# A change to a kernel

A Trainium2 kernel in Tile for eight cores. Each change is traced through the code before it is run; then its result is given, and at the end why.

## The inputs

From the reference program:

~~~python
kernel_name = 'mk_conv_preact_d2_conv_nhwc768_28efdd'
~~~

The reference program's inputs, by name, type and shape, before any split over the cores:

~~~text
x: bfloat16 [4, 32, 32, 768]
L0_conv_Wqkv: bfloat16 [768, 2304]
L0_conv_Wproj: bfloat16 [768, 768]
L0_conv_bproj: bfloat16 [768]
L0_conv_rel_pos_h: bfloat16 [63, 64]
L0_conv_rel_pos_w: bfloat16 [63, 64]
L1_conv_qkv_w: bfloat16 [768, 2304]
L1_conv_qkv_b: bfloat16 [2304]
L1_conv_proj_w: bfloat16 [768, 768]
L1_conv_proj_b: bfloat16 [768]
L1_conv_rel_pos_h: bfloat16 [95, 64]
L1_conv_rel_pos_w: bfloat16 [95, 64]
~~~

## The kernel

This version passes the check below.

~~~python
import concourse.bass as bass
import concourse.tile as tile
from concourse import mybir
from concourse.libnrt import PhysicalAddress, get_dma_mask_from_physical, logical_to_physical_core_id
from concourse.kernels.custom_comms.operand import DstId, remote_transfer
BF = mybir.dt.bfloat16
HF = mybir.dt.float16
F32 = mybir.dt.float32
AF = mybir.ActivationFunctionType
OP = mybir.AluOpType
AX = mybir.AxisListType
GROUPS = [list(range(8))]
NSYNC = mybir.DependencyInfo(mybir.DependencyClass.NoSync, mybir.DependencyReason.DATA)
XW = 768 + 4
SHIFT = 30.0
LO, HI = 1e-30, 1e25
def input_shard_spec():
    return {}
def kernel(tc, ins, outs):
    nc = tc.nc
    x = ins["x"].rearrange("b h w c -> b (h w) c")
    out = outs[0].rearrange("b h w c -> b (h w) c")
    V, S, G, T, SP = nc.vector, nc.scalar, nc.gpsimd, nc.tensor, nc.sync
    pid = SP.partition_id()
    hsel = pid // 4
    gsel = pid % 4
    from contextlib import ExitStack
    es = ExitStack()
    with es:
        P = lambda name, bufs=1: es.enter_context(tc.sbuf_pool(name=name, bufs=bufs))
        cst = P("cst")
        xin = P("xin", 4)
        xtp = P("xtp", 2)
        big = P("big", 2)
        one = P("one", 1)
        pp = P("pp", 6)
        sm = P("sm", 4)
        ps_s = es.enter_context(tc.psum_pool(name="ps_s", bufs=2))
        ps_o = es.enter_context(tc.psum_pool(name="ps_o", bufs=2))
        ps_m = es.enter_context(tc.psum_pool(name="ps_m", bufs=2))
        ident = cst.tile([128, 128], BF, name="ident")
        G.memset(ident[:], 0.0)
        G.affine_select(out=ident[:], in_=ident[:], compare_op=OP.not_equal, fill=1.0,
                        base=0, pattern=[[-1, 128]], channel_multiplier=1)
        identh = cst.tile([128, 128], HF, name="identh")
        V.tensor_copy(identh[:], ident[:])
        anti = cst.tile([128, 32], BF, name="anti")
        G.memset(anti[:], 0.0)
        for b in range(4):
            sl = anti[32 * b:32 * b + 32, :]
            G.affine_select(out=sl, in_=sl, compare_op=OP.not_equal, fill=1.0,
                            base=-31, pattern=[[1, 32]], channel_multiplier=1)
        gm = cst.tile([128, 128], F32, name="gm")
        G.memset(gm[:], 0.25)
        gmv = gm[:].rearrange("p (g r) -> p g r", r=4)
        G.affine_select(out=gmv, in_=gmv, compare_op=OP.is_ge, fill=0.0, base=0,
                        pattern=[[-4, 32], [0, 4]], channel_multiplier=1)
        G.affine_select(out=gmv, in_=gmv, compare_op=OP.is_ge, fill=0.0, base=3,
                        pattern=[[4, 32], [0, 4]], channel_multiplier=-1)
        shift = cst.tile([128, 1], F32, name="shift")
        G.memset(shift[:], -SHIFT)
        rcs = cst.tile([128, 4, 24], F32, name="rcs")
        ones = cst.tile([1, 128], BF, name="ones")
        G.memset(ones[:], 1.0)
        onesc = cst.tile([128, 1], F32, name="onesc")
        G.memset(onesc[:], 1.0)
        mhalf = cst.tile([128, 1], F32, name="mhalf")
        G.memset(mhalf[:], -0.5)
        kx = [[cst.tile([128, 1024], HF, name=f"kx{b}{j}") for j in range(3)] for b in range(2)]
        vx = [[cst.tile([128, 8, 65], HF, name=f"vx{b}{j}") for j in range(3)] for b in range(2)]
        def load_x(step):
            ts = []
            for t in range(4):
                tl = xin.tile([128, 2, 768], BF, name="xtok")
                SP.dma_start(out=tl[:], in_=x[bass.ds(hsel * 2 + step, 1), t * 256:(t + 1) * 256, :]
                             .rearrange("b (a p) c -> (b p) a c", p=128))
                ts.append(tl)
            return ts
        last_pow = []
        def behind_first(m):
            if last_pow:
                tc.add_manual_dep(m.ins, last_pow[0], NSYNC, reason="behind the first normalisation")
        def load_w(layer, w):
            raw = one.tile([128, 6, 576], BF, name="wraw", tag="xs")
            wqk = cst.tile([128, 6, 3, 2, 64], BF, name=f"wqk{layer}")
            wv = cst.tile([128, 6, 192], BF, name=f"wv{layer}")
            src = w.rearrange("(p j) n -> p j n", j=6)
            for i in range(2):
                SP.dma_start(out=raw[:, :, i * 192:i * 192 + 192], in_=src[:, :, bass.ds(gsel * 192 + 768 * i, 192)])
            SP.dma_start(out=wv[:], in_=src[:, :, bass.ds(gsel * 192 + 1536, 192)])
            for h in range(3):
                for i in range(2):
                    behind_first(G.tensor_copy(wqk[:, :, h, i, :],
                                               raw[:, :, i * 192 + h * 64:i * 192 + h * 64 + 64]))
            return wqk, wv
        xts = {0: load_x(0)}
        wts0 = load_w(0, ins["L0_conv_Wqkv"])
        def load_rel(layer, rh, rw):
            rt = []
            for nm, r in (("h", rh), ("w", rw)):
                st = cst.tile([63, 64], BF, name=f"rst{layer}{nm}")
                S.dma_start(out=st[:], in_=r[0:63, :])
                tr = cst.tile([128, 64], BF, name=f"rt{layer}{nm}")
                rt.append((st, tr))
            return rt
        def make_rel(rt):
            for st, tr in rt:
                pt = ps_m.tile([128, 64], BF, name="m")
                for o in (0, 64):
                    T.transpose(pt[o:o + 64, 0:63], st[:], ident[0:63, 0:63])
                V.tensor_copy(tr[:, 0:63], pt[:, 0:63])
            return [tr for _, tr in rt]
        rt0 = load_rel(0, ins["L0_conv_rel_pos_h"], ins["L0_conv_rel_pos_w"])
        rt1 = load_rel(1, ins["L1_conv_rel_pos_h"], ins["L1_conv_rel_pos_w"])
        bp0h = cst.tile([128, 6], BF, name="bp0h")
        S.dma_start(out=bp0h[:], in_=ins["L0_conv_bproj"].rearrange("(p j) -> p j", j=6))
        def onehots(todo):
            for b, j in todo:
                base = 64 if j != 1 else 0
                kh = kx[b][j][base:base + 32, :].rearrange("p (h w) -> p h w", h=32)
                kw = kx[b][j][base + 32:base + 64, :].rearrange("p (h w) -> p h w", h=32)
                for m in (G.tensor_copy(kh, anti[base:base + 32, :].unsqueeze(2).to_broadcast([32, 32, 32])),
                          G.tensor_copy(kw, anti[base + 32:base + 64, :].unsqueeze(1).to_broadcast([32, 32, 32])),
                          G.memset(vx[b][j][:, :, 64:65], 1.0)):
                    behind_first(m)
        onehots([(0, 0)])
        bb = ins["L1_conv_qkv_b"][:]
        b1h = cst.tile([128, 3], BF, name="b1h")
        b1 = cst.tile([128, 3], F32, name="b1")
        bp0 = cst.tile([128, 6], F32, name="bp0")
        bv1 = cst.tile([128, 192], BF, name="bv1")
        bout = cst.tile([128, 768], BF, name="bout")
        bout2 = cst.tile([128, 384], BF, name="bout2")
        wp0s = []
        def load_wp0():
            wp0s[:] = [cst.tile([128, 6, 768], BF, name="wp0", tag="wp")]
            SP.dma_start(out=wp0s[0][:], in_=ins["L0_conv_Wproj"].rearrange("(c p) n -> p c n", p=128))
        xres = [[cst.tile([128, 768], BF, name=f"xres{s}{i}") for i in range(2)] for s in range(2)]
        def load_rest():
            load_wp0()
            V.tensor_copy(bp0[:], bp0h[:])
            for s in range(2):
                for i in range(2):
                    SP.dma_start(out=xres[s][i][:], in_=x[2 * i + s].rearrange("(q s p) c -> q s p c", s=8, p=16)
                                 [:, bass.ds(pid, 1), :, :])
            for i in range(2):
                SP.dma_start(out=b1h[64 * i:64 * i + 64, :],
                             in_=bb[bass.ds(gsel * 192 + 768 * i, 192)].rearrange("(h d) -> d h", h=3))
            V.tensor_copy(b1[:], b1h[:])
            SP.dma_start(out=bv1[:], in_=bb[bass.ds(gsel * 192 + 1536, 192)].unsqueeze(0).to_broadcast([128, 192]))
            SP.dma_start(out=bout[:], in_=ins["L1_conv_proj_b"][:].unsqueeze(0).to_broadcast([128, 768]))
            for n in range(2):
                SP.dma_start(out=bout2[64 * n:64 * n + 64, :], in_=ins["L1_conv_proj_b"][384 * n:384 * n + 384]
                             .unsqueeze(0).to_broadcast([64, 384]))
        def gn_coeffs(me):
            pt = ps_m.tile([128, 2], F32, name="m")
            T.matmul(pt[:], gm[:], me, start=True, stop=True)
            g = sm.tile([128, 2], F32, name="gg")
            V.tensor_copy(g[:], pt[:])
            var = sm.tile([128, 1], F32, name="gvar")
            V.scalar_tensor_tensor(var[:], g[:, 0:1], g[:, 0:1], g[:, 1:2], OP.mult, OP.subtract)
            V.tensor_scalar(var[:], var[:], -1.0, 1e-5, OP.mult, OP.add)
            rs = sm.tile([128, 2], F32, name="grs")
            last_pow.append(G.tensor_tensor(rs[:, 0:1], var[:], mhalf[:], OP.pow).ins.name)
            V.tensor_scalar(rs[:, 1:2], g[:, 0:1], rs[:, 0:1], -1.0, OP.mult, OP.mult)
            return rs
        def to_e2(ag):
            V.scalar_tensor_tensor(ag[:, 1:2], ag[:, 0:1], ag[:, 0:1], ag[:, 1:2], OP.mult, OP.add)
        def prep0(step, res, both=False):
            xT = one.tile([128, 6, 1024], BF, name="xT", tag="shr")
            st = sm.tile([128, 16, 6], F32, name="bnst")
            for t in range(8):
                pt = ps_m.tile([128, 6, 128], BF, name="m")
                tv = xts[step][t // 2][:, t % 2, :].rearrange("q (p j) -> q p j", j=6)
                for j in range(6):
                    T.transpose(pt[:, j, :], tv[:, :, j], ident[:])
                ts = slice(t * 128, t * 128 + 128)
                S.copy(xT[:, :, ts], pt[:])
                for hh in range(2):
                    V.bn_stats(st[:, 2 * t + hh, :], xT[:, 3 * hh:3 * hh + 3, ts])
                yield 700
            if both:
                pt = ps_s.tile([128, 2, 512], F32, name="s")
                for i in range(18):
                    T.matmul(pt[:, i % 2, :], ident[:], xT[:, i % 6, 0:512], start=True, stop=True)
            ag = sm.tile([128, 2], F32, name="bnag")
            V.bn_aggr(ag[:], st[:].rearrange("p a b -> p (a b)"))
            to_e2(ag)
            rs = gn_coeffs(ag[:])
            xn = xtp.tile([128, 6, 1024], HF, name="xn")
            for j in range(6):
                if both and j % 3 == 2:
                    S.activation(xn[:, j, :], xT[:, j, :], AF.Identity, bias=rs[:, 1:2], scale=rs[:, 0:1])
                else:
                    V.tensor_scalar(xn[:, j, :], xT[:, j, :], rs[:, 0:1], rs[:, 1:2], OP.mult, OP.add)
            res["xn"] = xn
            yield 0
        def prep1(xr, res):
            me8 = xr[:, :, 768:XW].bitcast(F32)
            me = sm.tile([128, 2], F32, name="me")
            V.tensor_reduce(me[:], me8.rearrange("p r k -> p k r"), axis=AX.X, op=OP.add)
            rs = gn_coeffs(me[:])
            xn = xtp.tile([128, 6, 1024], HF, name="xn")
            for j in range(6):
                V.tensor_scalar(xn[:, j, :].rearrange("p (q r s) -> p q r s", q=8, r=8),
                                xr[:, :, j * 128:(j + 1) * 128].rearrange("p r (q s) -> p q r s", q=8),
                                rs[:, 0:1], rs[:, 1:2], OP.mult, OP.add)
            res["xn"] = xn
            yield 0
        def qkv(slot, h, wts, bias, rel, res, both=False):
            wqk, wv = wts
            xn = res["xn"]
            q = big.tile([128, 1024], HF, name=f"qx{h}")
            k, v = kx[slot][h], vx[slot][h]
            base = 64 if h == 1 else 0
            rb = 64 - base
            rh, rw = rel
            def qk(hf):
                hs = slice(hf * 512, hf * 512 + 512)
                pt = ps_m.tile([128, 512], F32, name="m")
                for j in range(6):
                    T.matmul(pt[:], wqk[:, j, h, :, :].rearrange("p a d -> p (a d)"), xn[:, j, hs],
                             start=(j == 0), stop=(j == 5))
                dq, dk = q[base:base + 64, hs], k[base:base + 64, hs]
                if both and hf == 0:
                    S.copy(dq, pt[0:64, :])
                    S.activation(dk, pt[64:128, :], AF.Copy, scale=0.125)
                elif bias is None:
                    V.tensor_copy(dq, pt[0:64, :])
                    V.tensor_scalar(dk, pt[64:128, :], 0.125, None, OP.mult)
                else:
                    V.tensor_scalar(dq, pt[0:64, :], bias[0:64, h:h + 1], None, OP.add)
                    V.tensor_scalar(dk, pt[64:128, :], bias[64:128, h:h + 1], 0.125, OP.add, OP.mult)
            def rel_rows():
                pe = ps_m.tile([128, 512], F32, name="m")
                bs = slice(base, base + 64)
                for i in range(32):
                    for c in range(2):
                        o = 64 * c
                        if i < 16:
                            a = 16 * c + i
                            T.matmul(pe[o:o + 32, i * 32:i * 32 + 32], rh[bs, a:a + 32],
                                     q[bs, a * 32:a * 32 + 32], start=True, stop=True, skip_group_check=True)
                        T.matmul(pe[o + 32:o + 64, i::32], rw[bs, i:i + 32],
                                 q[bs, 512 * c + i:512 * c + 512:32], start=True, stop=True, skip_group_check=True)
                for c in range(2):
                    S.copy(q[rb:rb + 64, c * 512:c * 512 + 512], pe[64 * c:64 * c + 64, :])
            yield 0
            for hf in range(2):
                qk(hf)
                yield 1600
            pv = ps_m.tile([128, 8, 64], F32, name="m")
            first = None
            for t in range(8):
                for j in range(6):
                    m = T.matmul(pv[:, t, :], xn[:, j, t * 128:t * 128 + 128], wv[:, j, h * 64:h * 64 + 64],
                                 start=(t == 0 and j == 0), stop=(j == 5), skip_group_check=True)
                    if t == 0 and j == 0:
                        first = m
                    elif j == 0:
                        tc.add_manual_dep(m.ins, first.ins.name, NSYNC, reason="bank clear first")
                if t == 3:
                    yield 850
            if bias is None:
                S.copy(v[:, :, 0:64], pv[:])
            else:
                V.tensor_tensor(v[:, :, 0:64], pv[:], bv1[:, h * 64:h * 64 + 64].unsqueeze(1).to_broadcast([128, 8, 64]),
                                OP.add)
            yield 850
            rel_rows()
            res[h] = q
            yield 900
        WHOLE = [(0, 8)]
        HALVES = [(0, 4), (4, 4)]
        TAPER = [(0, 4), (4, 2), (6, 2)]
        ORDER = [(h, q0, 4) for h in range(3) for q0 in (0, 4)]
        ORDER_HALVES = [(h, q0, nq) for q0, nq in HALVES for h in range(3)]
        ORDER_LAST = [(0, 0, 4), (0, 4, 2), (1, 0, 4), (2, 0, 4), (1, 4, 2), (2, 4, 2), (0, 6, 2), (1, 6, 2), (2, 6, 2)]
        last_av = []
        urgents = []
        def minus_max(slot, res, head):
            mx = sm.tile([128, 8], F32, name="mx")
            nm = sm.tile([128, 8], BF, name="nm")
            for t in range(8):
                sp = ps_s.tile([128, 2, 512], F32, name="s")
                for u in range(2):
                    T.matmul(sp[:, u, :], res[head][:, t * 128:t * 128 + 128],
                             kx[slot][head][:, u * 512:u * 512 + 512], start=True, stop=True)
                V.tensor_reduce(mx[:, t:t + 1], sp[:].rearrange("p u k -> p (u k)"), axis=AX.X, op=OP.max)
            V.tensor_scalar(nm[:], mx[:], -1.0, None, OP.mult)
            sp = ps_s.tile([128, 2, 512], F32, name="s")
            for t in range(8):
                T.matmul(sp[0:1, t // 4, t % 4 * 128:t % 4 * 128 + 128], nm[:, t:t + 1], ident[:],
                         start=True, stop=True, skip_group_check=True)
            row = pp.tile([1, 1024], BF, name="nmrow", tag="pr")
            V.tensor_copy(row[:], sp[0:1, :, :].rearrange("p u k -> p (u k)"))
            return row
        def warm(n, after):
            pt = ps_s.tile([128, 2, 512], F32, name="s")
            for i in range(n):
                m = T.matmul(pt[:, i % 2, :], identh[:], kx[0][0][:, 0:512], start=True, stop=True)
                tc.add_manual_dep(m.ins, after, NSYNC, reason="in the wait")
        def behind_urgent(m):
            for p in urgents:
                tc.add_manual_dep(m.ins, p, NSYNC, reason="output first")
        def attention(slot, res, fill, order, groups, hook, idx, safe=False):
            on = [big.tile([128, 8, 192], HF, name=f"on{q0}")[:, 0:nq, :] if nq == 8 else
                  big.tile([128, nq, 192], HF, name=f"on{q0}_{nq}", tag="on4" if q0 else "on0")[:]
                  for q0, nq in groups]
            left = [3 * nq for _, nq in groups]
            units = [(h, q0, nq, k0) for h, q0, nq in order for k0 in range(0, 8, 8 // nq)]
            sps = {}
            maxes = {}
            st = dict(until=0, quota=0.0, owed=0.0)
            def scores(n):
                head, q0, nq, k0 = units[n]
                while head not in res:
                    next(fill)
                if safe and head not in maxes:
                    maxes[head] = minus_max(slot, res, head)
                sp = ps_s.tile([128, 8 // nq, nq, 128], F32, name="s")
                for u in range(8 // nq):
                    kt = k0 + u
                    m = T.matmul(sp[:, u, :, :], kx[slot][head][:, kt * 128:kt * 128 + 128],
                                 res[head][:, q0 * 128:(q0 + nq) * 128], start=True, stop=not safe)
                    if u == 0:
                        behind_urgent(m)
                    if safe:
                        T.matmul(sp[:, u, :, :], ones[:], maxes[head][:, q0 * 128:(q0 + nq) * 128],
                                 start=False, stop=True)
                sps[n] = sp
            def filler(n):
                if n < st["until"]:
                    return
                st["owed"] += st["quota"]
                while st["owed"] >= 0:
                    c = next(fill, None)
                    if c is None:
                        return
                    if isinstance(c, tuple):
                        st["until"], st["quota"] = c
                        if n < st["until"]:
                            st["owed"] = 0.0
                            return
                    else:
                        st["owed"] -= c
            scores(0)
            scores(1)
            po = first = None
            for n, (head, q0, nq, k0) in enumerate(units):
                nk = 8 // nq
                if k0 == 0:
                    po = ps_o.tile([128, 4, 65], F32, name="o")
                pr = pp.tile([128, nk, nq * 128], BF, name="pr")
                S.activation(pr[:], sps.pop(n)[:].rearrange("p u q t -> p u (q t)"), AF.Exp,
                             bias=0.0 if safe else shift[:])
                if n + 2 < 24:
                    scores(n + 2)
                filler(n)
                for u in range(nk):
                    kt = k0 + u
                    for qs in range(nq):
                        m = T.matmul(po[:, qs, :], pr[:, u, qs * 128:qs * 128 + 128], vx[slot][head][:, kt, :],
                                     start=(kt == 0 and qs == 0), stop=(kt == 7), skip_group_check=True)
                        if u == 0 and qs == 0:
                            behind_urgent(m)
                        if kt == 0:
                            if qs == 0:
                                first = m
                            else:
                                tc.add_manual_dep(m.ins, first.ins.name, NSYNC, reason="bank clear first")
                if k0 + nk == 8:
                    rc = rcs[:, idx, head * 8 + q0:head * 8 + q0 + nq].unsqueeze(2)
                    V.reciprocal(rc, po[:, 0:nq, 64:65])
                    for i, (g0, gn) in enumerate(groups):
                        if g0 <= q0 < g0 + gn:
                            V.tensor_tensor(on[i][:, q0 - g0:q0 - g0 + nq, head * 64:head * 64 + 64],
                                            po[:, 0:nq, 0:64], rc.to_broadcast([128, nq, 64]), OP.mult)
                            left[i] -= nq
                            if left[i] == 0:
                                hook(on[i], i)
            last_av[:] = [m.ins.name]
            for c in fill:
                pass
        last_a2a = []
        def a2a(src, dst, pattern):
            with tc.collective(replica_groups=GROUPS, shared_outs=[dst], sems=1) as cc:
                inc = cc.remote_dma_broadcast_einops(dst, src, remote_sem=cc.sems[0], rearrange=pattern)
                cc.wait_inc(cc.sems[0], inc, acquire=[dst])
                last_a2a[:] = [cc.last_trigger.ins.name]
        x1own = [cst.tile([128, 6, 4, 2, 32], HF, name=f"x1own{s}") for s in range(2)]
        def send0(on):
            onr = big.tile([128, 8, 192], HF, name="onr")
            a2a(on, onr[:], "R (S p) q f -> S (q p) R f")
            return onr
        def finish0(step, onr, res):
            oT = big.tile([128, 6, 4, 2, 32], HF, name="oT")
            for i in range(2):
                src = onr[:, 4 * i:4 * i + 4, :].rearrange("p r f -> p (r f)")
                pt = ps_m.tile([128, 6, 128], HF, name="m")
                for c in range(6):
                    T.transpose(pt[:, c, :], src[:, c * 128:c * 128 + 128], identh[:])
                V.tensor_copy(oT[:, :, :, i, :], pt[:].rearrange("p c (h t) -> p c h t", h=4))
                yield 500
            wpv = wp0s[0][:].rearrange("p c (q j) -> p c q j", j=6)
            for j in range(6):
                pt = ps_m.tile([128, 4, 2, 32], F32, name="m")
                for c in range(6):
                    T.matmul(pt[:], wpv[:, c, :, j], oT[:, c, :, :, :], start=(c == 0), stop=(c == 5),
                             skip_group_check=True)
                    if c == 0:
                        for i in range(2):
                            T.matmul(pt[:, :, i, :], xres[step][i][:].rearrange("q (p j) -> q p j", j=6)[:, :, j],
                                     ident[:], start=False, stop=False, skip_group_check=True)
                V.tensor_scalar(x1own[step][:, j], pt[:], bp0[:, j:j + 1], None, OP.add)
                yield 950
            xsi = one.tile([128, 8, XW], mybir.dt.uint16, name="xs", tag="xs")
            xs = xsi[:].bitcast(HF)
            for i in range(2):
                src = x1own[step][:, :, :, i, :].rearrange("p j h t -> p (j h) t")
                V.tensor_copy(xs[:, 4 * i:4 * i + 4, 0:768].rearrange("p r (a t) -> p r a t", t=32),
                              src.unsqueeze(1).to_broadcast([128, 4, 24, 32]))
                st = sm.tile([128, 2, 6], F32, name="bnst1")
                for hh in range(2):
                    V.bn_stats(st[:, hh, :], src[:, 12 * hh:12 * hh + 12, :])
                ag = sm.tile([128, 2], F32, name="bnag")
                V.bn_aggr(ag[:], st[:].rearrange("p a b -> p (a b)"))
                to_e2(ag)
                V.tensor_scalar(xs[:, 4 * i:4 * i + 4, 768:XW].bitcast(F32),
                                ag[:].unsqueeze(1).to_broadcast([128, 4, 2]), 0.125, None, OP.mult)
            xri = big.tile([128, 8, XW], mybir.dt.uint16, name="xr")
            a2a(xsi[:], xri[:], "R p S f -> S p R f")
            res["xr"] = xri[:].bitcast(HF)
            yield 0
        opened = []
        def open_joint():
            onr = big.tile([32, 8, 192], HF, name="onr2", tag="onr")
            cm = tc.collective(replica_groups=GROUPS, shared_outs=[yrs[1, 0][:], onr[:]], sems=2, stream="joint",
                               alternate_barrier_sems=True)
            cc = cm.__enter__()
            for signal in cc.barrier_signals:
                tc.add_manual_dep(signal, last_a2a[0], NSYNC, reason="exchanges of values first")
            point_to_point(cc, [(1, 0)])
            opened[:] = [(cm, cc, onr)]
        def send_joint(on):
            cm, cc, onr = opened.pop()
            inc = cc.remote_dma_broadcast_einops(onr[:], on, remote_sem=cc.sems[1], rearrange="R (S p) q f -> S (q p) R f")
            cc.wait_inc(cc.sems[1], inc, acquire=[onr[:]])
            last_a2a[:] = [cc.last_trigger.ins.name]
            cm.__exit__(None, None, None)
            return onr
        def send1(on, nq):
            onr = big.tile([16 * nq, 8, 192], HF, name=f"onr{nq}", tag="onr")
            a2a(on, onr[:], "R (S p) q f -> S (q p) R f")
            return onr
        yrs = {}
        def landing(step, q0, nq):
            pool, tag = {(0, 0): (big, "xr"), (0, 4): (big, "xr"), (1, 0): (one, "shr"),
                         (1, 4): (one, "xs"), (1, 6): (xtp, "xn")}[step, q0]
            yrs[step, q0] = pool.tile([32 * nq, 8, 768], BF, name=f"yr{step}{q0}", tag=tag)
        def to_all(*key):
            y, yr = ys[key], yrs[key]
            with tc.collective(replica_groups=GROUPS, shared_outs=[yr[:]], sems=1, stream="all") as cc:
                inc = cc.remote_dma_broadcast_einops(yr[:], y[:], remote_sem=cc.sems[0], repeat="R p c -> S p R c")
                cc.wait_inc(cc.sems[0], inc, acquire=[yr[:]])
            store(*key)
        ys = {}
        last_proj, last_y = [], []
        def behind(m, earlier):
            tc.add_manual_dep(m.ins, earlier[0], NSYNC, reason="checked behind the last projection")
        def split_mask(mask, n):
            bits = [b for b in range(mask.bit_length()) if mask >> b & 1]
            return [sum(1 << b for b in bits[i::n]) for i in range(n)]
        def to_rank0(*keys):
            lands = [yrs[k][:] for k in keys]
            with tc.collective(replica_groups=GROUPS, shared_outs=lands, sems=len(keys), stream=keys[0],
                               alternate_barrier_sems=True) as cc:
                for signal in cc.barrier_signals:
                    tc.add_manual_dep(signal, last_a2a[0], NSYNC, reason="exchanges of values first")
                point_to_point(cc, keys)
        def point_to_point(cc, keys):
            for arm in tc.SwitchCoreId([mybir.EngineType.Pool], n=256):
                rank = arm.logical % 8
                chip = [logical_to_physical_core_id(arm.logical - rank + r, arm.node_id_4, trn_type="TRN2")
                        for r in range(8)]
                pa = PhysicalAddress.from_phys(chip[0])
                for k, sem in zip(keys, cc.sems):
                    y, yr = ys[k], yrs[k][:, rank, :]
                    w, cols = yr.shape[0], y.shape[1]
                    masks = split_mask(get_dma_mask_from_physical(arm.pa.phys, chip[0]), 768 // cols)
                    cc.remote_dma_fused([remote_transfer(
                        dst_ids=[DstId(rid=pa.rid, pnc=pa.pnc)],
                        dma_engine_mask=mask, remote_sem=sem.sem, src=y[w * n:w * n + w, :],
                        dst=yr[:, cols * n:cols * n + cols]) for n, mask in enumerate(masks)])
                if rank == 0:
                    inc = sum(get_dma_mask_from_physical(p, chip[0]).bit_count() for p in chip)
                    for k, sem in zip(keys, cc.sems):
                        cc.wait_inc(sem, inc, acquire=[yrs[k][:]])
        last_store = []
        def store(step, q0):
            yr = yrs[step, q0]
            for h in range(yr.shape[0] // 64):
                for i in range(2):
                    dst = out[2 * i + step].rearrange("(q s p) c -> q p s c", s=8, p=16)
                    r = 64 * h + 32 * i
                    for q in range(2):
                        d = SP.dma_start(out=dst[q0 + 2 * h + q], in_=yr[r + 16 * q:r + 16 * q + 16, :, :])
                        for p in last_store:
                            tc.add_manual_dep(d.ins, p, NSYNC, reason="stores in the order of their arrival")
                        last_store[:] = [d.ins.name]
        def collect(*key):
            urgents[:] = []
            to_rank0(key)
            with tc.If(pid == 0):
                store(*key)
        def finish1(step, q0, nq, onr, after=None, urgent=False):
            nh, c0, w = nq // 2, q0 // 2, 32 * nq
            oT = big.tile([128, 6, w], HF, name=f"oT{nq}", tag="oT")
            pt = ps_m.tile([128, 6, nh, 2, 32], HF, name="m")
            for i in range(2):
                src = onr[:, 4 * i:4 * i + 4, :].rearrange("p r f -> p (r f)")
                for c in range(6):
                    m = T.transpose(pt[:, c, :, i, :], src[:, c * 128:c * 128 + 128], identh[0:16 * nq, 0:16 * nq])
                    if after is not None:
                        tc.add_manual_dep(m.ins, after, NSYNC, reason="fills the wait for the last values")
            V.tensor_copy(oT[:], pt[:].rearrange("p c h i t -> p c (h i t)"))
            if urgent:
                urgents[:] = [m.ins.name]
            yield 1000 if urgent else 900
            if nq == 2:
                y = ys[step, q0] = big.tile([128, 384], BF, name=f"y{nq}", tag="y")
                pt = ps_m.tile([128, 384], F32, name="m")
                for j in range(6):
                    for n in range(2):
                        T.matmul(pt[64 * n:64 * n + 64, :].rearrange("q (p j) -> q p j", j=6)[:, :, j],
                                 x1own[step][:, j, c0:c0 + nh].rearrange("p h i t -> p (h i t)"),
                                 identh[:, 64 * n:64 * n + 64], start=(j == 0), stop=False, skip_group_check=True)
                for c in range(6):
                    for n in range(2):
                        m = T.matmul(pt[64 * n:64 * n + 64, :], oT[:, c, :], wp1s[0][:, c, n * 384:n * 384 + 384],
                                     start=False, stop=(c == 5), skip_group_check=True)
                last_proj[:] = [m.ins.name]
                last_y[:] = [V.tensor_tensor(y[:], pt[:], bout2[:], OP.add).ins.name]
                yield 1600
                return
            y = ys[step, q0] = big.tile([w, 768], BF, name=f"y{nq}", tag="y")
            for n in range(2):
                pt = ps_m.tile([w, 384], F32, name="m")
                pv = pt[:].rearrange("q (p j) -> q p j", j=6)
                for j in range(6):
                    T.matmul(pv[:, :, j], x1own[step][:, j, c0:c0 + nh].rearrange("p h i t -> p (h i t)"),
                             identh[:, 64 * n:64 * n + 64], start=(j == 0), stop=False, skip_group_check=True)
                for c in range(6):
                    m = T.matmul(pt[:], oT[:, c, :], wp1s[0][:, c, n * 384:n * 384 + 384], start=False,
                                 stop=(c == 5), skip_group_check=True)
                last_proj[:] = [m.ins.name]
                if urgent:
                    urgents[:] = [m.ins.name]
                m = V.tensor_tensor(y[:, n * 384:n * 384 + 384], pt[:], bout[0:w, n * 384:n * 384 + 384], OP.add)
                last_y[:] = [m.ins.name]
                yield (0 if n else 1000) if urgent else 1600
        def run(g):
            for _ in g:
                pass
        r0, r1, r2, r3 = {}, {}, {}, {}
        got = {}
        def check_sums():
            ok = sm.tile([128, 96], F32, name="ok")
            rv = rcs[:].rearrange("p a b -> p (a b)")
            behind(V.tensor_scalar(ok[:], rv, LO, None, OP.is_ge), last_y)
            V.scalar_tensor_tensor(ok[:], rv, HI, ok[:], OP.is_le, OP.mult)
            okm = sm.tile([128, 1], F32, name="okm")
            V.tensor_reduce(okm[:], ok[:], axis=AX.X, op=OP.min)
            pt = ps_m.tile([1, 1], F32, name="m")
            behind(T.matmul(pt[:], okm[:], onesc[:], start=True, stop=True), last_proj)
            mine = sm.tile([1, 2], F32, name="mine")
            V.tensor_copy(mine[:], pt[:].to_broadcast([1, 2]))
            every = sm.tile([1, 8, 2], F32, name="every")
            with tc.collective(replica_groups=GROUPS, shared_outs=[every[:]], sems=1, stream="sums") as cc:
                for signal in cc.barrier_signals:
                    tc.add_manual_dep(signal, last_a2a[0], NSYNC, reason="exchanges of values first")
                inc = cc.remote_dma_broadcast_einops(every[:], mine[:], remote_sem=cc.sems[0],
                                                     repeat="R p f -> S p R f")
                cc.wait_inc(cc.sems[0], inc, acquire=[every[:]])
            good = sm.tile([1, 1], F32, name="good")
            V.tensor_reduce(good[:], every[:].rearrange("p r f -> p f r")[:, 0:1, :], axis=AX.X, op=OP.add)
            bad = sm.tile([1, 1], mybir.dt.int32, name="bad")
            V.tensor_scalar(bad[:], good[:], 8 * 128 - 0.5, None, OP.is_lt)
            return bad
        def safe_path():
            last_store[:] = []
            load_wp0()
            nothing = iter(())
            for step in range(2):
                r = {}
                xts[step] = load_x(step)
                run(prep0(step, r))
                for h in range(3):
                    run(qkv(step, h, wts0, None, r0["rel0"], r))
                attention(step, r, nothing, ORDER, WHOLE, hook(step, WHOLE), step, True)
            rs = [{}, {}]
            for step in range(2):
                run(finish0(step, got[step, 0], rs[step]))
                run(prep1(rs[step]["xr"], rs[step]))
            load_wp1()
            for step in range(2):
                for h in range(3):
                    run(qkv(step, h, wts1, b1, r0["rel1"], rs[step]))
                attention(step, rs[step], nothing, ORDER_HALVES, HALVES, hook(2, HALVES), 2 + step, True)
                for i in range(2):
                    landing(0, 4 * i, 4)
                    yrs[step, 4 * i] = yrs[0, 4 * i]
                    run(finish1(step, 4 * i, 4, got[2, i]))
                    to_all(step, 4 * i)
        def start():
            yield from prep0(0, r0, True)
            r0["rel0"] = make_rel(rt0)
            yield from qkv(0, 0, wts0, None, r0["rel0"], r0, True)
        def slot0():
            xts[1] = load_x(1)
            load_rest()
            r0["rel1"] = make_rel(rt1)
            yield (0, 1000)
            yield from qkv(0, 1, wts0, None, r0["rel0"], r0)
            yield from prep0(1, r1)
            yield from qkv(0, 2, wts0, None, r0["rel0"], r0)
            yield from qkv(1, 0, wts0, None, r0["rel0"], r1)
        def slot1():
            yield (0, 2000)
            yield from qkv(1, 1, wts0, None, r0["rel0"], r1)
            yield from finish0(0, got[0, 0], r2)
            yield (7, 900)
            yield from qkv(1, 2, wts0, None, r0["rel0"], r1)
            yield (14, 1100)
            yield from prep1(r2["xr"], r2)
            yield (17, 1100)
            yield from qkv(0, 0, wts1, b1, r0["rel1"], r2)
        def slot2():
            yield (0, 2000)
            yield from qkv(0, 1, wts1, b1, r0["rel1"], r2)
            yield from finish0(1, got[1, 0], r3)
            yield from qkv(0, 2, wts1, b1, r0["rel1"], r2)
            yield (14, 1100)
            yield from prep1(r3["xr"], r3)
            landing(0, 0, 4)
            load_wp1()
            yield (15, 1400)
            yield from finish1(0, 0, 4, got[2, 0])
            to_all(0, 0)
            yield from qkv(1, 0, wts1, b1, r0["rel1"], r3)
        def slot3():
            landing(0, 4, 4)
            landing(1, 0, 4)
            landing(1, 4, 2)
            yield (0, 1700)
            yield from qkv(1, 1, wts1, b1, r0["rel1"], r3)
            yield (4, 1600)
            yield from qkv(1, 2, wts1, b1, r0["rel1"], r3)
            landing(1, 6, 2)
            yield (8, 1200)
            yield from finish1(0, 4, 4, got[2, 1])
            collect(0, 4)
            yield (17, 999)
            yield from finish1(1, 0, 4, got[3, 0], urgent=True)
            open_joint()
            urgents[:] = []
        def hook(s, groups):
            def f(on, i):
                got[s, i] = send0(on) if s < 2 else send_joint(on) if opened else send1(on, groups[i][1])
            return f
        run(start())
        onehots([(0, 1), (0, 2), (1, 0), (1, 1), (1, 2)])
        wts1 = load_w(1, ins["L1_conv_qkv_w"])
        attention(0, r0, slot0(), ORDER, WHOLE, hook(0, WHOLE), 0)
        attention(1, r1, slot1(), ORDER, WHOLE, hook(1, WHOLE), 1)
        wp1s = []
        def load_wp1():
            wp1s[:] = [cst.tile([128, 6, 768], BF, name="wp1", tag="wp")]
            SP.dma_start(out=wp1s[0][:], in_=ins["L1_conv_proj_w"].rearrange("(c p) n -> p c n", p=128))
        attention(0, r2, slot2(), ORDER_HALVES, HALVES, hook(2, HALVES), 2)
        attention(1, r3, slot3(), ORDER_LAST, TAPER, hook(3, TAPER), 3)
        with tc.If(pid == 0):
            store(1, 0)
        run(finish1(1, 4, 2, got[3, 1], last_av[0]))
        warm(2, last_proj[0])
        collect(1, 4)
        run(finish1(1, 6, 2, got[3, 2]))
        unsafe = check_sums()
        collect(1, 6)
        redo = nc.values_load(unsafe[:], min_val=0, max_val=1)
        with tc.If(redo != 0):
            safe_path()
~~~

## The check

Each version is built for the chip and then run in the instruction-level simulator with its race detector on. The run must end, and the outputs must be finite and agree with the reference within bounds. A version can fail by a data race, a semaphore race, a deadlock, NaN or inf, wrong values, a read of memory that it has not written, or a refusal by the build. The simulator fills memory that was never written with NaN and refuses most reads of bytes that still belong to an earlier tile. Tile gives a tile its slot at its first write; tiles of one tag take their slots in the order in which the code first writes them, while other ready work may be reordered; a deadlock over slots is found when the kernel is built.

## Change 1, to the kernel above

~~~diff
--- before.py
+++ after.py
@@ -76,7 +76,7 @@
                              .rearrange("b (a p) c -> (b p) a c", p=128))
                 ts.append(tl)
             return ts
-        last_pow = []
+        last_pow, last_coeff = [], []
         def behind_first(m):
             if last_pow:
                 tc.add_manual_dep(m.ins, last_pow[0], NSYNC, reason="behind the first normalisation")
@@ -108,7 +108,8 @@
                 pt = ps_m.tile([128, 64], BF, name="m")
                 for o in (0, 64):
                     T.transpose(pt[o:o + 64, 0:63], st[:], ident[0:63, 0:63])
-                V.tensor_copy(tr[:, 0:63], pt[:, 0:63])
+                m = V.tensor_copy(tr[:, 0:63], pt[:, 0:63])
+                tc.add_manual_dep(m.ins, last_coeff[0], NSYNC, reason="behind the first normalisation")
             return [tr for _, tr in rt]
         rt0 = load_rel(0, ins["L0_conv_rel_pos_h"], ins["L0_conv_rel_pos_w"])
         rt1 = load_rel(1, ins["L1_conv_rel_pos_h"], ins["L1_conv_rel_pos_w"])
@@ -138,7 +139,8 @@
         xres = [[cst.tile([128, 768], BF, name=f"xres{s}{i}") for i in range(2)] for s in range(2)]
         def load_rest():
             load_wp0()
-            V.tensor_copy(bp0[:], bp0h[:])
+            m = V.tensor_copy(bp0[:], bp0h[:])
+            tc.add_manual_dep(m.ins, last_coeff[0], NSYNC, reason="behind the first normalisation")
             for s in range(2):
                 for i in range(2):
                     SP.dma_start(out=xres[s][i][:], in_=x[2 * i + s].rearrange("(q s p) c -> q s p c", s=8, p=16)
@@ -155,37 +157,48 @@
         def gn_coeffs(me):
             pt = ps_m.tile([128, 2], F32, name="m")
             T.matmul(pt[:], gm[:], me, start=True, stop=True)
-            g = sm.tile([128, 2], F32, name="gg")
-            V.tensor_copy(g[:], pt[:])
+            g = pt
             var = sm.tile([128, 1], F32, name="gvar")
             V.scalar_tensor_tensor(var[:], g[:, 0:1], g[:, 0:1], g[:, 1:2], OP.mult, OP.subtract)
             V.tensor_scalar(var[:], var[:], -1.0, 1e-5, OP.mult, OP.add)
             rs = sm.tile([128, 2], F32, name="grs")
             last_pow.append(G.tensor_tensor(rs[:, 0:1], var[:], mhalf[:], OP.pow).ins.name)
-            V.tensor_scalar(rs[:, 1:2], g[:, 0:1], rs[:, 0:1], -1.0, OP.mult, OP.mult)
+            last_coeff.append(V.tensor_scalar(rs[:, 1:2], g[:, 0:1], rs[:, 0:1], -1.0, OP.mult, OP.mult).ins.name)
             return rs
         def to_e2(ag):
             V.scalar_tensor_tensor(ag[:, 1:2], ag[:, 0:1], ag[:, 0:1], ag[:, 1:2], OP.mult, OP.add)
         def prep0(step, res, both=False):
             xT = one.tile([128, 6, 1024], BF, name="xT", tag="shr")
+            nst = 14 if both else 16
             st = sm.tile([128, 16, 6], F32, name="bnst")
+            if both:
+                acc = sm.tile([128, 2], F32, name="acc")
             for t in range(8):
                 pt = ps_m.tile([128, 6, 128], BF, name="m")
                 tv = xts[step][t // 2][:, t % 2, :].rearrange("q (p j) -> q p j", j=6)
                 for j in range(6):
                     T.transpose(pt[:, j, :], tv[:, :, j], ident[:])
                 ts = slice(t * 128, t * 128 + 128)
+                if both and t == 7:
+                    sq = one.tile([128, 6, 128], BF, name="sq")
+                    S.activation(xT[:, :, ts], pt[:], AF.Copy, accum_out=acc[:, 0:1])
+                    S.activation(sq[:], xT[:, :, ts], AF.Square, accum_out=acc[:, 1:2])
+                    continue
                 S.copy(xT[:, :, ts], pt[:])
                 for hh in range(2):
-                    V.bn_stats(st[:, 2 * t + hh, :], xT[:, 3 * hh:3 * hh + 3, ts])
+                    V.bn_stats(st[:, 2 * t + hh, :],
+                               pt[:, 3 * hh:3 * hh + 3, :] if both else xT[:, 3 * hh:3 * hh + 3, ts])
                 yield 700
             if both:
                 pt = ps_s.tile([128, 2, 512], F32, name="s")
                 for i in range(18):
                     T.matmul(pt[:, i % 2, :], ident[:], xT[:, i % 6, 0:512], start=True, stop=True)
             ag = sm.tile([128, 2], F32, name="bnag")
-            V.bn_aggr(ag[:], st[:].rearrange("p a b -> p (a b)"))
+            V.bn_aggr(ag[:], st[:, 0:nst, :].rearrange("p a b -> p (a b)"))
             to_e2(ag)
+            if both:
+                V.tensor_scalar(acc[:], acc[:], 1.0 / 6144, None, OP.mult)
+                V.scalar_tensor_tensor(ag[:], ag[:], 0.875, acc[:], OP.mult, OP.add)
             rs = gn_coeffs(ag[:])
             xn = xtp.tile([128, 6, 1024], HF, name="xn")
             for j in range(6):
~~~

### Trace

1. The diff in its order.
 - New list `last_coeff` beside `last_pow`.
 - `make_rel`: the VectorE copy from a `ps_m` tile gets a NoSync edge from `last_coeff[0]`.
 - `load_rest`: the copy into `bp0` gets the same edge.
 - `gn_coeffs`: the SBUF tile `gg` and its copy go. `g = pt` makes `g` the `[128, 2]` F32 PSUM tile of `ps_m`. The final `tensor_scalar` records its name.
 - `prep0`: `nst` is 14 or 16. New tiles are `acc` `[128, 2]` F32 in `sm` and `sq` `[128, 6, 128]` BF in `one`. The t = 7 block goes to two ScalarE activations with `accum_out` and skips `bn_stats` and the yield. `bn_stats` reads PSUM when `both`. `bn_aggr` reads `st[:, 0:nst, :]`, and two VectorE operations merge `ag` and `acc`.

2. Is `last_coeff[0]` present when first used? `start()` runs `yield from prep0(0, r0, True)` to its end before `r0["rel0"] = make_rel(rt0)`, and that `prep0` calls `gn_coeffs(ag[:])`. The append comes first. `load_rest()` is called in `slot0`, after `run(start())`. Both index reads are safe.

3. Can the new edges form a cycle? The source is a VectorE instruction written earlier than both targets. It needs `var`, the GpSimd `pow` and the matmul with `gm`; none reads `rt0h`, `rt0w` or `bp0`. In `ps_m`, with two slots, the `gn_coeffs` tile is first written before the tiles of `make_rel`, so it does not need their slots to be released. No cycle arises.

4. `prep0` with `both`, trip t = 0: six transposes fill `pt` with 6·128·2 = 1536 bytes, which lies in one 2 KiB bank. `S.copy(xT[:, :, ts], pt[:])` reads it, then `bn_stats` reads `pt[:, 0:3, :]` and `pt[:, 3:6, :]`, 384 elements each. Do ScalarE and VectorE collide in that bank? The Trainium skill's PSUM page says even read against read on one bank and quadrant raises a collision. The accesses are of one Tile tile, and Tile serializes any two engines' accesses to one bank within a tensor. The question closes. A bf16 PSUM read by VectorE is legal, because reads may take any dtype at element alignment.

5. Middle trip t = 3 writes `st` rows 6 and 7; t = 6 writes rows 12 and 13. Trip t = 7 writes neither 14 nor 15. Are those never-written rows read? `V.bn_aggr(ag[:], st[:, 0:nst, :]...)` with `nst = 14` stops at row 13. The flattening stays contiguous, 84 floats. With `both` false, `nst = 16` and all 16 rows are written. No unwritten read follows.

6. Trip t = 7: `S.activation(xT[:, :, ts], pt[:], AF.Copy, accum_out=acc[:, 0:1])` writes the last block and its sum. `S.activation(sq[:], xT[:, :, ts], AF.Square, accum_out=acc[:, 1:2])` reads what the first wrote. This is same-engine read after write, ordered by Tile's dependency on `xT`. Both columns of `acc` are written, in fp32, before `V.tensor_scalar(acc[:], ...)`. Outputs are in SBUF, where bf16 is allowed. The `continue` drops only a yield, and this call is driven by `run`, which ignores yields.

7. Weights: 14 groups of 384 make 5376 elements, and 5376 / 6144 = 0.875. `acc` divided by 6144 is the block's sum over the whole count, 768 of 6144, or 0.125 of its mean. Since `to_e2(ag)` has turned variance into E[x²] first, `ag * 0.875 + acc` gives the full mean and mean square. Statistics of 14 blocks taken before and one taken after bf16 storage agree, as `pt` is already BF. The arithmetic is right.

8. Space: `sq` adds 1536 bytes per partition in `one`; `acc` adds a few small slots while `gg` leaves. Roughly: `cst` about 59 KB, `xin` 12, `xtp` 25, `one` 25, `big` 62, `pp` 12, `sm` about 5, together near 200,000 bytes. The limit is about 208 KiB, or about 212,800 bytes. The addition fits, with more than 5 KiB to spare.

9. Operands in `gn_coeffs`. The writer is `T.matmul(pt[:], gm[:], me, ...)`, so both columns are written. The changed reader is `V.scalar_tensor_tensor(var[:], g[:, 0:1], g[:, 0:1], g[:, 1:2], OP.mult, OP.subtract)`. Its first tensor input is `g[:, 0:1]`, the pointer scalar is `g[:, 0:1]`, and the second tensor input is `g[:, 1:2]`. With `g = pt` all three are in PSUM. Is that legal? The skill's PSUM page says a VectorE instruction may take at most one tensor input from PSUM, pointer scalars not counted. Given two, trn2 reads the second as zeros and reports no error. Leaving out the pointer scalar, two tensor inputs remain. The removed `V.tensor_copy(g[:], pt[:])` was what put both in SBUF. This suspicion does not close: the instruction breaks a hardware rule on every schedule, in all four normalisations of the ordinary path.

10. What would follow if the instruction were accepted? With zeros for `g[:, 1:2]`, `var` becomes mean². The next line gives 1e-5 − mean² in place of variance + 1e-5. `pow` with −0.5 then yields a scale of several hundred, or NaN where mean² exceeds 1e-5. So values would be wrong or NaN if the zeros are modelled, and right only if both inputs are read as written. The silence described in the page concerns the chip; whether the builder tests for this operand pair is not printed.

11. The other new PSUM reads: `V.tensor_scalar(rs[:, 1:2], g[:, 0:1], rs[:, 0:1], ...)` has one PSUM tensor input and an SBUF pointer scalar, which is legal. GpSimd's `pow` reads `var` and `mhalf`, both in SBUF. The merge `scalar_tensor_tensor(ag, ag, 0.875, acc, ...)` has both inputs in SBUF. `bn_stats` has one input.

12. Weighing: statistics coverage, edges, bank access and space all close. The sole fault is the pair of PSUM tensor inputs in the `var` line, certain on every schedule and met when the kernel is built, ahead of any execution. An operand combination that the hardware rules do not allow is most likely refused by the build; a simulator that models the zeros would instead show NaN or wrong values, and one that does neither would let it through.

Verdict before the run: the build refuses it (chance of passing: 23 in 100).

### Result

The version was refused by the build.

~~~text
ValueError: I-331: both tensor inputs of this Vector instruction are in PSUM, and the engine takes the second as zeros. Copy one of them to SBUF first
I-331 was traced at kernel.py:200
~~~

## Trying a fix

Step 9 found this. I-331's "both tensor inputs" are `g[:, 0:1]` and `g[:, 1:2]` of the `var` line, in PSUM since `g = pt`. A repair must leave one PSUM tensor input per instruction; splitting the arithmetic does so without restoring the removed copy.

~~~diff
--- before.py
+++ after.py
@@ -160,6 +160,6 @@
             g = pt
             var = sm.tile([128, 1], F32, name="gvar")
-            V.scalar_tensor_tensor(var[:], g[:, 0:1], g[:, 0:1], g[:, 1:2], OP.mult, OP.subtract)
-            V.tensor_scalar(var[:], var[:], -1.0, 1e-5, OP.mult, OP.add)
+            V.tensor_scalar(var[:], g[:, 0:1], g[:, 0:1], -1.0, OP.mult, OP.mult)
+            V.scalar_tensor_tensor(var[:], g[:, 1:2], 1e-5, var[:], OP.add, OP.add)
             rs = sm.tile([128, 2], F32, name="grs")
             last_pow.append(G.tensor_tensor(rs[:, 0:1], var[:], mhalf[:], OP.pow).ins.name)
~~~

The first line gives −mean² from one PSUM tensor and a pointer scalar, which does not count. The second adds mean square and 1e-5, with `var` in SBUF as its other input. The sum is the variance plus 1e-5 as before, apart from rounding, in two instructions. No tile is added. What remains is a fault the refusal hid, in the pointer scalar from PSUM, `accum_out`, or the space for `sq`; each looks sound. Chance of passing: 82 in 100.

The patched version passed the check.

The run confirms that this program builds and agrees with the reference within bounds; the patched version was not run on a chip. The patch cures the fault: each of the two rewritten instructions has one PSUM tensor input. It gives up no part of the change, since `g = pt` stays, and alters only the rounding of `var`. `accum_out`, the merge and the edges passed together; no run tested any of them alone.

## Why change 1 failed

The PSUM page of the Trainium skill gives the rule that decides the case: a VectorE instruction may take at most one tensor input from PSUM, pointer scalars not counted. Before the change, `V.tensor_copy(g[:], pt[:])` into the SBUF tile `gg` protected the `var` line, because that copy has a single PSUM input and all later reads of `g` were in SBUF.

On a chip. The build refuses this version, so no program exists and nothing reaches a chip.

The trace in hindsight. Step 7 speaks of 14 blocks, but `bn_stats` covers 14 groups of 384 elements from the seven blocks t = 0 to 6; its counts and weights are right, so the conclusion of that step stands. Step 6 says that the `continue` drops only a yield; it also skips `S.copy` and the two `bn_stats` calls, whose work the two activations take over, so its conclusion stands too. Step 9 decided the case, by sorting the three `g` operands. Steps 10 and 12 left open whether the builder tests for the pair, so the refusal was a likelihood there; the message settles that it does. The patched version still holds the new edges, the 14-row statistics, the 0.875 merge, `sq` and the PSUM reads of `bn_stats`, and it passed, so the closings of steps 2 to 8 met no objection in that run. It also keeps the last `tensor_scalar` of `gn_coeffs` reading PSUM, which step 11 called legal. Step 10's wrong scale or NaN was not run.

To carry over. When a change drops a copy out of PSUM and lets Vector instructions read the matmul's tile directly, count the tensor inputs of each one that now lie in PSUM, leaving out pointer scalars and the inputs of the `MATCH_VALUE_LOAD` + `FIND_INDEX_8` and `MATCH_VALUE_LOAD` + `MATCH_REPLACE_8` pairs; more than one is refused.
